# A change to a kernel

A Trainium2 kernel in raw Bass for eight cores. Each change is traced through the code before it is run; then its result is given, and at the end why.

## The inputs

From the reference program:

~~~python
kernel_name = 'mk_sandwich_d1_jaxref_2048_f50f7f'
~~~

The reference program's inputs, by name, type and shape, before any split over the cores:

~~~text
L0_attn_x: float32 [4, 4096, 2048]
L0_attn_wq: float32 [2048, 2048]
L0_attn_wk: float32 [2048, 2048]
L0_attn_wv: float32 [2048, 2048]
L0_attn_wo: float32 [2048, 2048]
L0_attn_fq1_w: float32 [128, 128]
L0_attn_fq1_b: float32 [128]
L0_attn_fq2_w: float32 [128, 128]
L0_attn_fq2_b: float32 [128]
L0_attn_fk1_w: float32 [128, 128]
L0_attn_fk1_b: float32 [128]
L0_attn_fk2_w: float32 [128, 128]
L0_attn_fk2_b: float32 [128]
L0_attn_norm_w: float32 [128]
L0_ffn_pweight: float32 [2048, 2048, 4]
L0_ffn_nweight: float32 [2048, 2048, 4]
L0_ffn_exps: float32 [4]
L0_ffn_bexps: float32 [4]
L0_ffn_mask_weight: float32 [4]
L0_ffn_scale: float32 [1]
L0_ffn_pbias: float32 [2048, 4]
L0_ffn_nbias: float32 [2048, 4]
L0_ffn_biasscale: float32 [1]
~~~

## The kernel

This version passes the check below. Parts that the changes do not touch are left out, as marked.

~~~python
import contextlib
import numpy as np
import ml_dtypes
import concourse.bass as bass
import concourse.mybir as mybir
from concourse.bass_utils import run_bass_kernel_spmd
F32 = mybir.dt.float32
BF16 = mybir.dt.bfloat16
AF = mybir.ActivationFunctionType
OP = mybir.AluOpType
AX = mybir.AxisListType
D = 2048
H = 16
DK = 128
TILE = 512
TB = 4
NIC = 16
NPS = 64
NFS = 64
# ... lines 20 to 32 left out
def background():
    at = {}
    jobs = []
    def add(s, half, job):
        at.setdefault((s, half), []).append(len(jobs))
# ... lines 38 to 48 left out
    return jobs, at
# ... lines 50 to 64 left out
for _t in range(3):
    STAGES_AT[16 * _t + 17] = [("o", _t, fb, ALL) for fb in range(4)]
for _t in range(2):
    STAGES_AT[16 * _t + 20] = [("f", _t, fb, ALL) for fb in range(4)]
END_STAGES = ([("f", 2, fb, ALL) for fb in range(3)] + [("o", 3, fb, ALL) for fb in range(4)] +
              [("f", 2, 3, ALL)] +
              [("f", 3, fb, pair) for pair in ((0, 1), (2, 3)) for fb in range(4)])
# ... lines 72 to 75 left out
def ring_plan():
# ... lines 77 to 88 left out
    def stage(name, t, fb):
        for ic in range(16):
            plan.append((name, fb * 16 + ic, False))
    for f in range(NFS):
        t, h = f // H, f % H
        g, tb = v_part(f + 64)
# ... lines 95 to 107 left out
        for (name, n, fb, tbs) in STAGES_AT.get(f, []):
            stage(name, n, fb)
            ends[name, n, fb, tbs[0]] = len(plan)
    for (name, n, fb, tbs) in END_STAGES:
        stage(name, n, fb)
        ends[name, n, fb, tbs[0]] = len(plan)
# ... lines 114 to 124 left out
def build():
# ... lines 126 to 134 left out
    fb_d = din("fb", [128, 4])
    pb_d = din("pbk", [128, 512])
    normw_d = din("normw", [128, 1])
    coef_d = din("coef", [128, 10])
    bexps_d = din("bexps", [128, 4])
    pbias_d = din("pbias", [128, 64])
    nbias_d = din("nbias", [128, 64])
    out_d = nc.dram_tensor("out", [2048, D], F32, kind="ExternalOutput").ap()
    sc_w = {n: nc.dram_tensor("sc_w" + n, [64, 128, 1024], BF16, kind="Internal").ap()
            for n in "kqvof"}
# ... lines 145 to 151 stand in the diff
            return stack.enter_context(nc.sbuf_tensor(name, shape, dt))
        def sem(name):
            return stack.enter_context(nc.semaphore(name))
        ln_h = [sbuf("ln_h0", [128, NIC * TILE], BF16), sbuf("ln_h1", [128, NIC * TILE], BF16)]
        ln_l = [sbuf("ln_l0", [128, NIC * TILE], BF16), sbuf("ln_l1", [128, NIC * TILE], BF16)]
        obuf = sbuf("obuf", [128, TB * D])
        abuf = sbuf("abuf", [128, TB * D])
        xs = sbuf("xs", [128, D])
# ... lines 160 to 162 left out
        st_f = sbuf("st_f", [128, H * DK])
# ... lines 164 to 168 left out
        kqf = sbuf("kqf", [128, 512])
        on = sbuf("on", [128, 512])
        k_h = sbuf("k_h", [128, 512], BF16)
# ... lines 172 to 174 left out
        kp_h = sbuf("kp_h", [128, 512], BF16)
        kp_l = sbuf("kp_l", [128, 512], BF16)
        qp_h = sbuf("qp_h", [128, 512], BF16)
        qp_l = sbuf("qp_l", [128, 512], BF16)
        kt_h = sbuf("kt_h", [128, 512], BF16)
        kt_l = sbuf("kt_l", [128, 512], BF16)
        sm_h = sbuf("sm_h", [128, 512], BF16)
        sm_l = sbuf("sm_l", [128, 512], BF16)
        fmw_h = sbuf("fmw_h", [128, 512], BF16)
        fmw_l = sbuf("fmw_l", [128, 512], BF16)
# ... lines 185 to 191 stand in the diff
        gn_r = sbuf("gn_r", [128, 4])
        cc = sbuf("cc", [128, 10])
        ncc = sbuf("ncc", [128, 4])
# ... lines 195 to 201 stand in the diff
        def row4(tb):
            return slice(tb * D, (tb + 1) * D)
        def result_of(name, n, tb):
            if name == "f" and n == 2:
                return (ln_h, ln_l)[tb // 2][1][:, (tb % 2) * 4096:(tb % 2 + 1) * 4096].bitcast(F32)
# ... lines 207 to 212 stand in the diff
        b16hl = [xs[:, 240 + 8 * i:248 + 8 * i].bitcast(BF16) for i in range(2)]
        outb = abuf[:, 6144:7168].bitcast(BF16), abuf[:, 6144:8192].bitcast(BF16)
        def acc_of(j):
            return on[:] if j < JOBS_AT[64, 0][0] else abuf[:, 7168:7680]
        PK = stack.enter_context(nc.psum_tensor("pk", [128, 512], F32))
        PQ = stack.enter_context(nc.psum_tensor("pq", [128, 512], F32))
        PV = stack.enter_context(nc.psum_tensor("pv", [128, 512], F32))
        PF = [stack.enter_context(nc.psum_tensor(f"pf{i}", [128, 512], F32)) for i in range(2)]
        PX = stack.enter_context(nc.psum_tensor("px", [128, 512], F32))
        PO = stack.enter_context(nc.psum_tensor("po", [128, 512], F32))
        PS = stack.enter_context(nc.psum_tensor("ps", [128, 512], F32))
        VP = (PV, PQ, PO, PS)
        WB = ((PK, PQ, PV, PS), (PF[0], PF[1], PX, PO))
        EA, EB = (PQ, PV, PF[0], PK), (PF[1], PX, PS, PO)
        END_BANKS = ((PS, PK, PQ, PV), (PK, PQ, PV, PF[0]), (PK, PF[1], PX, PS),
                     EA, EB, EA, EB, EA) + ((PQ, PV), (PO, PS)) * 4
        TR = (PF[0], PF[1], PX, PF[0])
        ld_c = sem("ld_c")
        ld_x0 = [sem(f"ld_first{i}") for i in range(4)]
        ld_b = sem("ld_b")
        ld_x = [sem(f"ld_x{i}") for i in range(2)]
        ld_id = sem("ld_id")
        ld_xs = sem("ld_xs")
        ld_xr = [sem(f"ld_xr{i}") for i in range(4)]
        ld_st = [sem(f"ld_st{i}") for i in range(3)]
# ... lines 238 to 243 stand in the diff
        st_x2 = [sem(f"st_x2_{i}") for i in range(4)]
        st_out = sem("st_out")
        fm_sc = sem("fm_sc")
        fm_hi = sem("fm_hi")
        fm_lo = sem("fm_lo")
        co_sig = sem("co_sig")
        bi_clip = sem("bi_clip")
        bi_act = sem("bi_act")
# ... lines 252 to 274 left out
        ks_hi = sem("ks_hi")
        ks_lo = sem("ks_lo")
        qs_hi = sem("qs_hi")
        qs_lo = sem("qs_lo")
        fm_mm = sem("fm_mm")
        fm_b = sem("fm_b")
        fm_x = sem("fm_x")
        kps_hi = sem("kps_hi")
# ... lines 283 to 289 stand in the diff
        sta = sem("sta")
        sts_hi = sem("sts_hi")
        sts_lo = sem("sts_lo")
        sc_mm = sem("sc_mm")
        sc_m = sem("sc_m")
        sc_hi = sem("sc_hi")
        sc_lo = sem("sc_lo")
        o_mm = sem("o_mm")
        o_sq = sem("o_sq")
# ... lines 299 to 305 stand in the diff
        def stage(u):
            return abuf[:, (u % 3) * 2048:(u % 3 + 1) * 2048]
        def job_stage(u):
            buf = STAGING[u][0]
            return stage(buf) if buf < 3 else obuf[:, (buf - 1) * 2048:buf * 2048]
        def piece(n):
            return ring[:, (n % R) * 1024:(n % R + 1) * 1024]
        def map_index(f, q):
            return 64 + 2 * f + q
# ... lines 315 to 352 left out
        def _(gpsimd):
            def load_ahead(t, tb):
                src = xp_d if t < 4 else xo_d
                row = (t % 4) * TILE + tb * 128
                gpsimd.wait_ge(ln_tr, 16 * (t - 1) + 8 + 4 * (tb + 1))
                gpsimd.dma_start(obuf[:, (tb % 2) * D:(tb % 2 + 1) * D],
                                 src[row:row + 128, :]).then_inc(ld_x[tb % 2], 16)
# ... lines 360 to 386 left out
            def load_xs(src, t, tb):
                row = t * TILE + tb * 128
                gpsimd.dma_start(xs[:], src[row:row + 128, :]).then_inc(ld_xs, 16)
            n_self = 0
            def store_pieces(first, last):
                nonlocal n_self
# ... lines 393 to 398 left out
            for dst, src in ((bpr, pbias_d), (bnr, nbias_d), (bex, bexps_d)):
                gpsimd.dma_start(dst, src).then_inc(ld_b, 16)
            load_job(0)
            for s in range(-3, 64):
                t, h = s // H, s % H
# ... lines 404 to 423 left out
            for f in range(NFS):
                t, h = f // H, f % H
                for half in range(2):
# ... lines 427 to 430 left out
                    if t >= 1 and hs in N2_AT:
# ... lines 432 to 434 left out
                        row = (t - 1) * TILE + tb * 128
# ... lines 436 to 442 left out
                    if 1 <= t <= 2 and hs in N4_AT:
# ... lines 444 to 446 left out
                        row = (t - 1) * TILE + tb * 128
# ... lines 448 to 466 left out
            for tb in range(4):
                if tb in (1, 2):
                    gpsimd.wait_ge(o_mm, (0, 60, 64)[tb])
                if tb == 3:
                    gpsimd.wait_ge(sta, 128)
                row = 3 * TILE + tb * 128
                gpsimd.dma_start(xr[tb], xo_d[row:row + 128, :]).then_inc(ld_xr[tb], 16)
            for tb in range(4):
                gpsimd.wait_ge(x2_ok, 13 + tb)
                gpsimd.wait_ge(st_x2[tb], 16 * 3)
                row = 2 * TILE + tb * 128
                gpsimd.dma_start(xr[tb], sc_x2[row:row + 128, :]).then_inc(ld_xr[tb], 16)
            for n in range(2, 4):
                for tb in range(4):
                    gpsimd.wait_ge(y_ok, 4 * n + tb + 1)
                    row = n * TILE + tb * 128
                    gpsimd.dma_start(out_d[row:row + 128, :], result_of("f", n, tb)
                                     ).then_inc(st_out, 16)
        @block.tensor
        def _(tensor):
            rn = 0
# ... lines 488 to 494 stand in the diff
                tensor.matmul(out, lT_hi, r_lo, start=False, stop=False)
                return tensor.matmul(out, lT_lo, r_hi, start=False, stop=stop)
            def take(name, pid):
                nonlocal rn
                n = rn
                rn += 1
                assert PLAN[n][0:2] == (name, pid)
                if SELF[n]:
# ... lines 503 to 505 left out
                return piece(n)
            def transposes(src, parity_before):
                nonlocal n_ln
                base = n_ln
                tensor.wait_ge(ln_x, base // 4 + 1)
                tensor.wait_ge(fm_x, n_map)
                tensor.wait_ge(ln_lo, base)
                if parity_before and copied > 0:
                    tensor.wait_ge(wt_ev, copied)
# ... lines 515 to 521 stand in the diff
                        at = (grp * 4 + j) * 128
                        e = tensor.transpose(TR[grp][:, j * 128:(j + 1) * 128],
                                             src[:, at:at + 128], id128f[:])
                    e.then_inc(ln_tr, 1)
                n_ln += 4
            def ln_of(t):
                return ln_h[t % 2], ln_l[t % 2]
            def values_part(s, window):
                g, q = v_part(s)
# ... lines 531 to 535 left out
                for j in range(4):
                    ic = 4 * q + j
                    w = take("v", (g % 4) * 16 + ic)
                    for tb in range(4):
                        at = slice(ic * TILE + tb * 128, ic * TILE + (tb + 1) * 128)
                        e = mm3(VP[tb][:], lh[:, at], ll[:, at], w[:, 0:512], w[:, 512:1024],
                                ic == 0, ic == 15)
# ... lines 543 to 545 left out
            def projection(bank, w, j, lh, ll):
                for i in range(4):
                    ic = 4 * j + i
                    at = slice(ic * TILE, (ic + 1) * TILE)
                    e = mm3(bank[:], w[:, i * 256:i * 256 + 128], w[:, i * 256 + 128:i * 256 + 256],
                            lh[:, at], ll[:, at], ic == 0, ic == 15)
                e.then_inc(rg_use, 1)
            def map_early(g):
                nonlocal n_map
                tensor.wait_ge(ks_lo, g + 1)
                tensor.wait_ge(fm_x, n_map)
                tensor.wait_ge(ln_lo, n_ln)
                for c in range(4):
                    at = slice(c * 128, (c + 1) * 128)
                    e = mm3(PF[c // 2][:, (c % 2) * 256:(c % 2 + 1) * 256],
                            k_h[:, at], k_l[:, at], fmw_h[:, 256:512], fmw_l[:, 256:512],
# ... lines 562 to 564 left out
            def state_early(g):
                nonlocal n_kv
                vg = g // 4
                tensor.wait_ge(kts_lo, g + 1)
                tensor.wait_ge(vp_lo, 4 * (vg + 1))
                tensor.wait_ge(sta, g)
                tensor.wait_ge(ln_lo, n_ln)
                vh, vl = vb_h[vg % 2], vb_l[vg % 2]
                for tb in range(4):
                    col = slice(tb * 512 + (g % 4) * 128, tb * 512 + (g % 4 + 1) * 128)
                    at = slice(tb * 128, (tb + 1) * 128)
                    e = mm3(PX[:, 0:128], kt_h[:, at], kt_l[:, at], vh[:, col], vl[:, col],
                            tb == 0, tb == 3)
                e.then_inc(kv_mm, 1)
# ... lines 579 to 583 left out
            for s in range(-3, NPS + 1):
                t, h = s // H, s % H
# ... lines 586 to 595 left out
            def feature_map(q, s_h, s_l):
                nonlocal n_map
                tensor.wait_ge(fm_x, n_map)
                tensor.wait_ge(ln_lo, n_ln)
                for i in range(2):
                    at = slice((2 - 2 * q + i) * 128, (3 - 2 * q + i) * 128)
                    e = mm3(PF[i][:], fmw_h[:, at], fmw_l[:, at], s_h[:], s_l[:], True, True)
# ... lines 603 to 607 left out
                    transposes(abuf[:, tb * D:(tb + 1) * D], True)
                if t < 3 and hs in T1_AT:
                    transposes(xs, True)
            def stage_matmuls(name, n, fb, tbs, banks):
                nonlocal copied
                ah, al = (o_h, o_l) if name == "o" else ln_of(min(n, 2))
                if name == "f":
                    for i in range(len(tbs)):
                        tensor.matmul(banks[i][:], ones2[:], bias2[:, fb * 512:(fb + 1) * 512],
# ... lines 617 to 624 stand in the diff
                                w[:, 512:1024], ic == 0 and name == "o", ic == 15)
                    e.then_inc(rg_use, 1)
                copied += len(tbs)
            def stages(f):
                for (name, n, fb, tbs) in STAGES_AT.get(f, []):
                    if fb == 0:
                        tensor.wait_ge(ks_lo, 65 + f)
                        tensor.wait_ge(qs_lo, 1 + f)
                        tensor.wait_ge(vf_lo, f)
                        tensor.wait_ge(sc_m, f)
# ... lines 635 to 641 stand in the diff
                    if name == "f" and fb == 0:
                        tensor.wait_ge(ln_lo, n_ln)
                        tensor.wait_ge(ld_bias, 16)
# ... lines 645 to 670 stand in the diff
                        mm3(PO[:, at], qp_h[:, at], qp_l[:, at], sc_h[:, at], sc_l[:, at],
                            j == 0, False)
                        e = mm3(PO[:, at], sm_h[:, at], sm_l[:, at], vh[:, col], vl[:, col],
                                False, j == 3)
                    e.then_inc(o_mm, 1)
            def rest(f):
                nonlocal n_kv
                if f < NFS:
                    tensor.wait_ge(ks_lo, 64 + f + 1)
                    feature_map(0, k_h, k_l)
                if 1 <= f <= NFS:
# ... lines 682 to 684 left out
                    tensor.wait_ge(kps_lo, i + 1)
                    tensor.wait_ge(qps_lo, i + 1)
                    tensor.wait_ge(sc_m, i)
                    if f == NFS:
                        tensor.wait_ge(wt_ev, COPIED["f", 2, 0, 0])
                    if i == 0:
                        tensor.wait_ge(vp_lo, 68)
                    for j in range(4):
                        at = slice(j * 128, (j + 1) * 128)
# ... lines 694 to 700 stand in the diff
                    vh, vl = vb_h[vg % 2], vb_l[vg % 2]
                    for j in range(4):
                        at = slice(j * 128, (j + 1) * 128)
                        col = slice(j * 512 + (g % 4) * 128, j * 512 + (g % 4 + 1) * 128)
                        e = mm3(PX[:, at], kt_h[:, at], kt_l[:, at], vh[:, col], vl[:, col],
# ... lines 706 to 717 stand in the diff
                has_v = 1 <= f <= 60
                lh, ll = ln_of(t)
                vlh, vll = ln_of(vg // 4)
                def values(ic):
                    w = take("v", (vg % 4) * 16 + ic)
                    at = slice(ic * TILE + vtb * 128, ic * TILE + (vtb + 1) * 128)
                    mm3(PV[:], vlh[:, at], vll[:, at], w[:, 0:512], w[:, 512:1024],
                        ic == 0, ic == 15).then_inc(rg_use, 1)
# ... lines 726 to 758 left out
            def next_stage():
                (name, n, fb, tbs), banks = next(e_banks)
                stage_matmuls(name, n, fb, tbs, banks)
# ... lines 762 to 770 left out
            tensor.wait_ge(fm_x, n_map)
            next_stage()
            middle(65)
            tensor.wait_ge(wt_ev, COPIED["f", 2, 1, 0])
            tensor.wait_ge(sta, n_kv)
            tensor.wait_ge(sc_m, 64)
            next_stage()
            rest(65)
# ... lines 779 to 785 stand in the diff
                next_stage()
            tensor.wait_ge(wt_ev, COPIED["o", 3, 2, 3])
            next_stage()
            for tb in range(4):
                transposes(obuf[:, row4(tb)], True)
            tensor.wait_ge(ln_lo, n_ln)
            before = [COPIED["f", 2, 3, 3]] * 2 + [COPIED["f", 3, fb, pair + 1]
                                                   for pair in (0, 2) for fb in range(4)]
# ... lines 794 to 797 left out
        def _(scalar):
# ... lines 799 to 802 left out
            scalar.dma_start(id128f[:], id128f_d).then_inc(ld_id, 16)
            for dst, src in ((trimask[:], trimask_d), (fmb[:], fb_d),
                             (kqf[:], fm_d), (bkp[:], pb_d), (nw_sb[:], normw_d),
                             (cc[:], coef_d)):
                scalar.dma_start(dst, src).then_inc(ld_c, 16)
            def root():
                nonlocal n_root
# ... lines 810 to 813 left out
            def norm_high(t, tb):
                nonlocal n_ln
                dst = ln_h[t % 2].rearrange("p (ic tt) -> p ic tt", ic=NIC)
                for grp in range(4):
                    n_ln += 1
                    scalar.wait_ge(ln_tr, n_ln)
                    scalar.copy(dst[:, grp * 4:(grp + 1) * 4, tb * 128:(tb + 1) * 128],
                                TR[grp].rearrange("p (j c) -> p j c", j=4)).then_inc(ln_hi, 1)
            def piece_high(n):
                nonlocal n_self
                u = n_self // 4
                name = PLAN[n][0]
                src = stage(u)[:, (n_self % 4) * 512:(n_self % 4 + 1) * 512]
# ... lines 827 to 831 left out
                if name == "k":
                    scalar.copy(piece(n).rearrange("p (i hl o) -> p i hl o", i=4, hl=2)[:, :, 0, :],
                                src.rearrange("p (i o) -> p i o", i=4)).then_inc(rg_hi, 1)
                else:
                    scalar.copy(piece(n)[:, 0:512], src).then_inc(rg_hi, 1)
                n_self += 1
            def job_start(j):
                nonlocal n_sig
# ... lines 840 to 851 left out
                if kind == "q":
                    scalar.copy(outb[1].rearrange("p (g hl o) -> p g hl o", g=16, hl=2)[:, :, 0, :],
# ... lines 854 to 859 left out
            def job_finish(j):
                if JOBS[j][0] == "f":
# ... lines 862 to 864 left out
                    scalar.copy(outb[0][:, 0:512], acc_of(j)).then_inc(bg_hi, 1)
# ... lines 866 to 875 left out
            def map_first(i, q):
                scalar.wait_ge(fm_mm, i + 1)
                scalar.wait_ge(fm_x, i)
# ... lines 879 to 889 left out
            scalar.copy(fmw_h[:], kqf[:]).then_inc(fm_hi, 1)
            for s in range(-3, NPS + 1):
                t, h = s // H, s % H
# ... lines 893 to 898 left out
                if q == 3:
                    scalar.wait_ge(rg_use, ENDS["vp", s])
                    if g >= 2:
                        scalar.wait_ge(kv_mm, 4 * g - 4)
                    for tb in range(4):
                        scalar.copy(vb_h[g % 2][:, tb * 512:(tb + 1) * 512], VP[tb][:]
                                    ).then_inc(vp_hi, 1)
                if s >= 1:
                    scalar.wait_ge(fm_x, s)
                    if s >= 2:
                        scalar.wait_ge(kv_mm, s - 1)
                    scalar.copy(kt_h[:], kqf[:]).then_inc(kts_hi, 1)
# ... lines 911 to 922 left out
                if 0 <= s < NPS:
                    scalar.wait_ge(rg_use, ENDS["k", s])
                    scalar.copy(k_h[:], PK[:]).then_inc(ks_hi, 1)
# ... lines 926 to 941 left out
                    norm_high(t + 1, T1_AT[hs])
            def copies(name, n, fb, tbs, banks):
                scalar.wait_ge(rg_use, ENDS[name, n, fb, tbs[0]])
                for i, tb in enumerate(tbs):
                    scalar.copy(result_of(name, n, tb)[:, fb * 512:(fb + 1) * 512],
                                banks[i][:]).then_inc(wt_ev, 1)
            def middle(f):
                if 1 <= f <= NFS:
# ... lines 950 to 957 stand in the diff
                    scalar.wait_ge(sc_lo, i + 1)
                    scalar.activation(on[:], PO[:], AF.Square, bias=0.0, scale=1.0
                                      ).then_inc(o_sq, 1)
                if 1 <= f <= NFS:
                    if f > 1:
                        scalar.wait_ge(o_mm, f - 1)
                    scalar.copy(qp_h[:], kqf[:]).then_inc(qps_hi, 1)
                if 2 <= f <= NFS + 1:
                    scalar.wait_ge(o_var, f - 1)
# ... lines 967 to 978 stand in the diff
                    scalar.wait_ge(sta, 64 + i + 1)
                    if i > 0:
                        scalar.wait_ge(o_mm, i)
# ... lines 982 to 992 stand in the diff
                window(t, 2 * h)
                token_roots(t, 2 * h)
                if f < 16:
                    jobs_at(64 + f, 0)
                scalar.wait_ge(rg_use, ENDS["k", 64 + f] - (2 if 1 <= f <= 60 else 0))
                scalar.copy(k_h[:], PK[:]).then_inc(ks_hi, 1)
                if f < 16:
                    jobs_end(64 + f, 0)
# ... lines 1001 to 1005 left out
                if 1 <= f <= 60:
# ... lines 1007 to 1010 left out
                    else:
                        scalar.wait_ge(kv_mm, 4 * vg - 4)
                    scalar.copy(vb_h[vg % 2][:, vtb * 512:(vtb + 1) * 512], PV[:]
                                ).then_inc(vf_hi, 1)
                scalar.wait_ge(rg_use, ENDS["q", 64 + f])
                scalar.copy(q_h[:], PQ[:]).then_inc(qs_hi, 1)
# ... lines 1017 to 1019 left out
                for (name, n, fb, tbs) in STAGES_AT.get(f, []):
                    if name == "o" and fb == 0:
# ... lines 1022 to 1025 left out
                    copies(name, n, fb, tbs, WB[fb % 2])
# ... lines 1027 to 1048 left out
        def _(vector):
# ... lines 1050 to 1057 left out
            def low(dst, bank, hi):
                return vector.scalar_tensor_tensor(dst, bank, 1.0, hi, OP.mult, OP.subtract)
            def statistics(src):
                nonlocal n_root
                n_root += 1
                for j in range(4):
                    vector.bn_stats(mv[:, j * 6:(j + 1) * 6], src[:, j * 512:(j + 1) * 512])
                vector.drain()
                vector.bn_aggr(stat[:], mv[:])
                vector.drain()
                vector.tensor_scalar(rstd[:], stat[:, 1:2], EPS, None, OP.add)
# ... lines 1069 to 1072 left out
            def normalise(blk):
                return vector.tensor_scalar(blk, blk, stat[:, 0:1], rstd[:, 0:1],
                                            OP.subtract, OP.mult)
            def norm_low(t, tb):
                nonlocal n_ln
                at = (slice(None), slice(None), slice(tb * 128, (tb + 1) * 128))
                hi = ln_h[t % 2].rearrange("p (ic tt) -> p ic tt", ic=NIC)[at]
                lo = ln_l[t % 2].rearrange("p (ic tt) -> p ic tt", ic=NIC)[at]
                for grp in range(4):
                    n_ln += 1
                    vector.wait_ge(ln_hi, n_ln)
                    low(lo[:, grp * 4:(grp + 1) * 4, :],
                        TR[grp].rearrange("p (j c) -> p j c", j=4),
                        hi[:, grp * 4:(grp + 1) * 4, :]).then_inc(ln_lo, 1)
            def piece_low(n):
                nonlocal n_self
                src = stage(n_self // 4)[:, (n_self % 4) * 512:(n_self % 4 + 1) * 512]
                n_self += 1
                vector.wait_ge(rg_hi, n_self)
                if PLAN[n][0] == "k":
                    p4 = piece(n).rearrange("p (i hl o) -> p i hl o", i=4, hl=2)
                    vector.tensor_tensor(p4[:, :, 1, :], src.rearrange("p (i o) -> p i o", i=4),
                                         p4[:, :, 0, :], OP.subtract).then_inc(rg_lo, 1)
                else:
                    vector.tensor_tensor(piece(n)[:, 512:1024], src, piece(n)[:, 0:512],
                                         OP.subtract).then_inc(rg_lo, 1)
            def job_start(j):
                nonlocal n_sig
                kind, i = JOBS[j]
                u = LOAD0[j]
                if kind == "f":
                    acc = acc_of(j)
                    vector.drain()
                    for k in range(2):
                        n_sig += 1
                        vector.wait_ge(bg_sig, n_sig)
                        for n in range(4):
                            src = job_stage(u + k)[:, n * 512:(n + 1) * 512]
                            if k == 0 and n == 0:
                                vector.tensor_scalar(acc, src, cc[:, 0:1], None, OP.mult)
                            else:
                                vector.scalar_tensor_tensor(
                                    acc, src, (cc, ncc)[k][:, n:n + 1], acc, OP.mult, OP.add)
# ... lines 1116 to 1124 left out
                if kind == "q":
                    vector.tensor_tensor(o4[:, :, 1, :], s3, o4[:, :, 0, :], OP.subtract)
                else:
                    vector.scalar_tensor_tensor(o4[:, :, 1, :], s3, nw_sb[:, 0:1],
                                                o4[:, :, 0, :], OP.mult, OP.subtract)
                vector.drain().then_inc(bg_free, 1)
                vector.drain().then_inc(bg_lo, 1)
            def job_finish(j):
                if JOBS[j][0] == "f":
                    vector.wait_ge(bg_hi, j + 1)
                    vector.tensor_tensor(outb[0][:, 512:1024], acc_of(j), outb[0][:, 0:512],
                                         OP.subtract).then_inc(bg_lo, 1)
# ... lines 1137 to 1146 left out
            def coefficients():
                vector.wait_ge(co_sig, 1)
                vector.tensor_tensor(cc[:, 0:4], cc[:, 0:4], cc[:, 4:8], OP.mult)
                vector.drain()
                vector.tensor_scalar(cc[:, 0:4], cc[:, 0:4], cc[:, 8:9], None, OP.mult)
                vector.drain()
                vector.tensor_scalar(ncc[:], cc[:, 0:4], -1.0, None, OP.mult)
                vector.wait_ge(ld_b, 16 * 3)
                vector.tensor_tensor(bnr, bpr, bnr, OP.subtract)
                vector.drain()
                d4 = bnr.rearrange("p (j n) -> p n j", n=4)
                vector.tensor_scalar(b16, d4[:, 0, :], bex[:, 0:1], None, OP.mult)
                vector.drain()
                for n in range(1, 4):
                    vector.scalar_tensor_tensor(b16, d4[:, n, :], bex[:, n:n + 1], b16,
                                                OP.mult, OP.add)
# ... lines 1163 to 1173 left out
                vector.tensor_tensor(b16, cnt, sgn, OP.mult)
                vector.tensor_scalar(cc[:, 9:10], cc[:, 9:10], 1.0 / 15.0, None, OP.mult)
                vector.drain()
                vector.tensor_scalar(b16, b16, cc[:, 9:10], None, OP.mult)
# ... lines 1178 to 1180 left out
                vector.tensor_tensor(b16hl[1], b16, b16hl[0], OP.subtract)
# ... lines 1182 to 1195 left out
            vector.tensor_scalar(kqf[:, 0:128], kqf[:, 0:128], SCALE, None, OP.mult)
            vector.tensor_scalar(fmb[:, 0:1], fmb[:, 0:1], SCALE, None, OP.mult)
            vector.drain().then_inc(fm_sc, 1)
            vector.wait_ge(fm_hi, 1)
            vector.tensor_tensor(fmw_l[:], kqf[:], fmw_h[:], OP.subtract).then_inc(fm_lo, 1)
            def add_state_early(g):
                sl = slice((g % H) * DK, (g % H + 1) * DK)
                vector.wait_ge(kv_mm, g + 1)
                vector.tensor_tensor(st_f[:, sl], st_f[:, sl], PX[:, 0:128], OP.add
                                     ).then_inc(sta, 1)
            for s in range(-3, NPS + 1):
                t, h = s // H, s % H
# ... lines 1208 to 1213 left out
                if q == 3:
                    for tb in range(4):
                        at = slice(tb * 512, (tb + 1) * 512)
                        vector.wait_ge(vp_hi, 4 * g + tb + 1)
                        low(vb_l[g % 2][:, at], VP[tb][:], vb_h[g % 2][:, at]).then_inc(vp_lo, 1)
                if s >= 1:
                    vector.wait_ge(fm_mm, s)
                    for b in range(2):
# ... lines 1222 to 1224 left out
                        vector.tensor_tensor(
                            kqf[:, b * 256:(b + 1) * 256].rearrange("p (c d) -> p c d", c=2),
                            f4[:, :, 0, :], f4[:, :, 1, :], OP.mult)
                        vector.drain()
                    vector.drain().then_inc(fm_x, 1)
                    vector.wait_ge(kts_hi, s)
                    vector.tensor_tensor(kt_l[:], kqf[:], kt_h[:], OP.subtract
                                         ).then_inc(kts_lo, 1)
# ... lines 1233 to 1239 left out
                if 0 <= s < NPS:
                    vector.wait_ge(ks_hi, s + 1)
                    low(k_l[:], PK[:], k_h[:]).then_inc(ks_lo, 1)
# ... lines 1243 to 1245 left out
                    if h in P1_AT:
                        tb = P1_AT[h]
                        blk = obuf[:, (tb % 2) * D:(tb % 2 + 1) * D]
                        vector.wait_ge(ld_x[tb % 2], 16 * (2 * t + tb // 2 + 1))
                        statistics(blk)
                        normalise(blk)
                        vector.drain().then_inc(ln_x, 1)
            def next_xs():
# ... lines 1254 to 1264 stand in the diff
                vector.wait_ge(ln_sd, n_root)
                vector.reciprocal(rstd[:], rstd[:])
                vector.drain()
# ... lines 1268 to 1278 stand in the diff
            def token_norms(t, hs):
                if t >= 1 and hs in N2_AT:
                    tb = N2_AT[hs]
                    next_xs()
                    add_norm("o", t - 1, tb, xs[:], abuf[:, row4(tb)])
                    vector.drain().then_inc(x2_ok, 1)
                if t >= 1 and hs in N3_AT:
                    tb = N3_AT[hs]
# ... lines 1287 to 1306 left out
            def product(i, q):
                vector.wait_ge(fm_b, i - 63)
                vector.drain()
                vector.scalar_tensor_tensor(kqf[:], PF[1][:], fmb[:, 3 - 2 * q:4 - 2 * q], f1b[:],
                                            OP.add, OP.mult)
                vector.drain().then_inc(fm_x, 1)
            def product(i, q):
                vector.wait_ge(fm_b, i - 63)
                vector.drain()
                vector.scalar_tensor_tensor(kqf[:], PF[1][:], fmb[:, 3 - 2 * q:4 - 2 * q], f1b[:],
                                            OP.add, OP.mult)
                vector.drain().then_inc(fm_x, 1)
            def middle(f):
                if f == 0:
# ... lines 1321 to 1330 stand in the diff
                                         AX.X, OP.add)
                    vector.drain()
                    vector.tensor_scalar(gn_r[:], gn_s[:], 1.0 / DK, EPS, OP.mult, OP.add)
                    vector.drain().then_inc(o_var, 1)
                if 1 <= f <= NFS:
                    vector.wait_ge(qps_hi, f)
                    vector.tensor_tensor(qp_l[:], kqf[:], qp_h[:], OP.subtract
                                         ).then_inc(qps_lo, 1)
                if 2 <= f <= NFS + 1:
                    vector.wait_ge(o_sd, f - 1)
                    vector.reciprocal(gn_r[:], gn_r[:])
                    vector.drain()
                    vector.tensor_tensor(on.rearrange("p (c e) -> p c e", e=128),
                                         PO.rearrange("p (c e) -> p c e", e=128),
                                         gn_r[:].unsqueeze(2).to_broadcast([128, 4, 128]),
# ... lines 1346 to 1351 stand in the diff
                    i = f - 1
                    sl = slice((i % H) * DK, (i % H + 1) * DK)
                    vector.tensor_copy(sc_f[:, 0:128], st_f[:, sl])
                    vector.wait_ge(kv_mm, 64 + i + 1)
                    for j in range(4):
                        before = st_f[:, sl] if j == 0 else sc_f[:, j * 128:(j + 1) * 128]
                        after = st_f[:, sl] if j == 3 else sc_f[:, (j + 1) * 128:(j + 2) * 128]
                        vector.tensor_tensor(after, before, PX[:, j * 128:(j + 1) * 128], OP.add)
                        vector.drain()
                    vector.drain().then_inc(sta, 1)
                if f < NFS:
                    vector.wait_ge(kps_hi, f + 1)
                    vector.tensor_tensor(kp_l[:], kqf[:], kp_h[:], OP.subtract
                                         ).then_inc(kps_lo, 1)
# ... lines 1366 to 1374 stand in the diff
                                         ).then_inc(sts_lo, 1)
# ... lines 1376 to 1386 stand in the diff
                window(t, 2 * h)
                token_norms(t, 2 * h)
                if f < 16:
                    jobs_at(64 + f, 0)
                vector.wait_ge(ks_hi, 64 + f + 1)
                low(k_l[:], PK[:], k_h[:]).then_inc(ks_lo, 1)
                if f < 16:
                    jobs_end(64 + f, 0)
# ... lines 1395 to 1399 left out
                if 1 <= f <= 60:
                    at = slice(vtb * 512, (vtb + 1) * 512)
                    vector.wait_ge(vf_hi, f)
                    low(vb_l[vg % 2][:, at], PV[:], vb_h[vg % 2][:, at]).then_inc(vf_lo, 1)
                vector.wait_ge(qs_hi, f + 1)
                low(q_l[:], PQ[:], q_h[:]).then_inc(qs_lo, 1)
# ... lines 1406 to 1419 left out
            for tb in range(4):
# ... lines 1421 to 1425 left out
                vector.tensor_scalar(obuf[:, row4(tb)], blk, stat[:, 0:1], rstd[:, 0:1],
                                     OP.subtract, OP.mult)
# ... lines 1428 to 1442 left out
def by_head(w):
    return np.ascontiguousarray(
        w.reshape(16, 128, 4, 4, 128).transpose(0, 2, 4, 3, 1)).reshape(64, 128, 512)
def by_block(w):
    return np.ascontiguousarray(
        w.reshape(4, 512, 16, 128).transpose(0, 2, 3, 1)).reshape(64, 128, 512)
def bits_by_block(w):
    return np.ascontiguousarray(
        w.reshape(4, 512, 16, 128, 4).transpose(0, 2, 3, 4, 1)).reshape(64, 128, 2048)
def kernel(**inputs):
    a = {k: np.asarray(v, dtype=np.float32) for k, v in inputs.items()}
    x = np.ascontiguousarray(a["L0_attn_x"])
    nc = build()
    zeros = np.zeros((2048, D), np.float32)
    def rows(v):
        return np.ascontiguousarray(np.broadcast_to(v.reshape(1, -1), (128, v.size)))
    fk_bias = np.concatenate([a["L0_attn_fk1_b"], a["L0_attn_fk2_b"]] * 2)
    common = {
# ... lines 1461 to 1466 left out
        "fm": np.ascontiguousarray(np.concatenate(
            [a[f"L0_attn_{n}_w"].T for n in ("fq1", "fq2", "fk1", "fk2")], axis=1)),
        "fb": np.ascontiguousarray(np.stack(
            [a[f"L0_attn_{n}_b"] for n in ("fq1", "fq2", "fk1", "fk2")], axis=1)),
        "pbk": rows(fk_bias),
        "normw": np.ascontiguousarray(a["L0_attn_norm_w"].reshape(128, 1)),
        "coef": rows(np.concatenate([a["L0_ffn_mask_weight"], a["L0_ffn_exps"],
                                     a["L0_ffn_scale"], a["L0_ffn_biasscale"]])),
        "bexps": rows(a["L0_ffn_bexps"]),
        "pbias": np.ascontiguousarray(a["L0_ffn_pbias"].reshape(128, 64)),
        "nbias": np.ascontiguousarray(a["L0_ffn_nbias"].reshape(128, 64)),
    }
    in_maps = []
    for c in range(8):
        b, hf = c // 2, c % 2
        m = dict(common)
        m["xo"] = np.ascontiguousarray(x[b, hf * 2048:(hf + 1) * 2048])
        m["xp"] = zeros if hf == 0 else np.ascontiguousarray(x[b, 0:2048])
        in_maps.append(m)
    res = run_bass_kernel_spmd(nc, in_maps, core_ids=list(range(8)))
    out = np.empty((4, 4096, D), np.float32)
# ... lines 1488 to 1491 left out
~~~

## The check

Each version is built for the chip and then run in the instruction-level simulator with its race detector on. The run must end, and the outputs must be finite and agree with the reference within bounds. A version can fail by a data race, a semaphore race, a deadlock, NaN or inf, wrong values, a read of memory that it has not written, or a refusal by the build. The simulator fills memory that was never written with NaN and refuses most reads of bytes that still belong to an earlier tile.

## Change 1, to the kernel above

~~~diff
--- before.py
+++ after.py
@@ -145,7 +145,7 @@
     sc_bias = nc.dram_tensor("sc_bias", [2, D], BF16, kind="Internal").ap()
     sc_x2 = nc.dram_tensor("sc_x2", [2048, D], F32, kind="Internal").ap()
     id128f_d = nc.inline_tensor(np.eye(128, dtype=np.float32), name="id128f").ap()
-    trimask_d = nc.inline_tensor(np.tile(np.triu(np.ones((128, 128))), (1, 4)).astype(
+    trimask_d = nc.inline_tensor(np.triu(np.ones((128, 128))).astype(
         ml_dtypes.bfloat16), name="trimask").ap()
     with contextlib.ExitStack() as stack:
         def sbuf(name, shape, dt=F32):
@@ -185,7 +185,7 @@
         fmb = sbuf("fmb", [128, 4])
         nw_sb = sbuf("nw_sb", [128, 1])
         mv = sbuf("mv", [128, 24])
-        mvs = {"o": sbuf("mvo", [128, 96]), "f": sbuf("mvf", [128, 96])}
+        mvs = sbuf("mvs", [128, 96])
         stat = sbuf("stat", [128, 2])
         rstd = sbuf("rstd", [128, 1])
         gn_s = sbuf("gn_s", [128, 4])
@@ -195,7 +195,9 @@
         bias2 = sbuf("bias2", [2, D], BF16)
         ones2 = sbuf("ones2", [2, 128], BF16)
         id128f = sbuf("id128f_s", [128, 128])
-        trimask = sbuf("trimask_s", [128, 512], BF16)
+        trimask = sbuf("trimask_s", [128, 128], BF16)
+        on_h = sbuf("on_h", [128, 512], BF16)
+        on_l = sbuf("on_l", [128, 512], BF16)
         o_h = obuf[:, 0:4096].bitcast(BF16)
         o_l = obuf[:, 4096:8192].bitcast(BF16)
         xr = [xs[:], vb[:, 0:4096].bitcast(F32), vb[:, 4096:8192].bitcast(F32), st_f[:]]
@@ -207,6 +209,9 @@
             if name == "f" and n == 3:
                 return obuf[:, row4(tb)]
             return abuf[:, row4(tb)]
+        mv_end = k_h[:, 0:192].bitcast(F32)
+        def mv_of(name, n, tb):
+            return (mv_end if name == "f" and n >= 2 else mvs)[:, tb * 24:(tb + 1) * 24]
         bkp = sc_f
         bpr, bnr, bex = xs[:, 0:64], xs[:, 64:128], xs[:, 128:132]
         b16, b16a, sgn, cnt = (xs[:, 160 + 16 * i:176 + 16 * i] for i in range(4))
@@ -238,6 +243,8 @@
         ld_r = [sem(f"ld_r{i}") for i in range(R)]
         ld_bg = [sem(f"ld_bg{i}") for i in range(5)]
         ld_bias = sem("ld_bias")
+        ld_kt = sem("ld_kt")
+        ld_o = [sem(f"ld_o{i}") for i in range(2)]
         st_r = [sem(f"st_r{i}") for i in range(R)]
         st_bg = sem("st_bg")
         st_bias = sem("st_bias")
@@ -283,7 +290,6 @@
         kps_lo = sem("kps_lo")
         qps_hi = sem("qps_hi")
         qps_lo = sem("qps_lo")
-        kt_tr = sem("kt_tr")
         kts_hi = sem("kts_hi")
         kts_lo = sem("kts_lo")
         kv_mm = sem("kv_mm")
@@ -299,7 +305,6 @@
         o_var = sem("o_var")
         o_sd = sem("o_sd")
         o_n = sem("o_n")
-        o_tr = sem("o_tr")
         os_hi = sem("os_hi")
         os_lo = sem("os_lo")
         block = stack.enter_context(nc.Block())
@@ -488,7 +493,6 @@
             n_ln = 0
             n_map = 0
             n_kv = 0
-            n_kt = 0
             copied = 0
             def mm3(out, lT_hi, lT_lo, r_hi, r_lo, start, stop):
                 tensor.matmul(out, lT_hi, r_hi, start=start, stop=False)
@@ -515,7 +519,6 @@
                 for grp in range(4):
                     if grp == 2:
                         tensor.wait_ge(sta, n_kv)
-                        tensor.wait_ge(kts_lo, n_kt)
                     if grp == 3:
                         tensor.wait_ge(ln_lo, base + 1)
                     for j in range(4):
@@ -617,8 +620,8 @@
                                       start=True, stop=False)
                 for ic in range(16):
                     w = take(name, fb * 16 + ic)
-                    if name == "o" and fb == 0 and ic == 15:
-                        tensor.wait_ge(os_lo, 16 * n + 16)
+                    if name == "o" and fb == 0 and ic in (0, 15):
+                        tensor.wait_ge(ld_o[ic % 2], 32 * (8 * n + 8))
                     for i, tb in enumerate(tbs):
                         at = slice(ic * TILE + tb * 128, ic * TILE + (tb + 1) * 128)
                         e = mm3(banks[i][:], ah[:, at], al[:, at], w[:, 0:512],
@@ -635,7 +638,7 @@
                     elif fb == 1:
                         tensor.wait_ge(fm_x, n_map)
                         tensor.wait_ge(sta, n_kv)
-                        tensor.wait_ge(os_lo, f - 1)
+                        tensor.wait_ge(o_n, f - 1)
                         tensor.wait_ge(ln_lo, n_ln)
                     else:
                         tensor.wait_ge(wt_ev, COPIED[name, n, fb - 2, 3])
@@ -645,26 +648,18 @@
                         tensor.wait_ge(ones_ok, 1)
                     stage_matmuls(name, n, fb, tbs, WB[fb % 2])
             def middle(f):
-                nonlocal n_kt
                 if f == 0:
                     state_early(63)
                 if 1 <= f <= NFS:
                     tensor.wait_ge(qs_lo, f)
                     feature_map(1, q_h, q_l)
-                    tensor.wait_ge(sta, 64 + f - 1)
-                    tensor.wait_ge(fm_x, map_index(f - 1, 0) + 1)
-                    for j in range(4):
-                        at = slice(j * 128, (j + 1) * 128)
-                        e = tensor.transpose(PX[:, at], kqf[:, at], id128f[:])
-                    e.then_inc(kt_tr, 1)
-                    n_kt = 64 + f
                 if 2 <= f <= NFS + 1:
                     i = f - 2
                     g = 64 + i
                     vh, vl = vb_h[g // 4 % 2], vb_l[g // 4 % 2]
                     tensor.wait_ge(sc_lo, i + 1)
                     tensor.wait_ge(sts_lo, i + 1)
-                    tensor.wait_ge(os_lo, i)
+                    tensor.wait_ge(o_n, i)
                     for j in range(4):
                         at = slice(j * 128, (j + 1) * 128)
                         col = slice(j * 512 + (g % 4) * 128, j * 512 + (g % 4 + 1) * 128)
@@ -694,7 +689,8 @@
                         e = mm3(PS[:, at], kp_h[:, at], kp_l[:, at], qp_h[:, at], qp_l[:, at],
                                 j == 0, j == 3)
                     e.then_inc(sc_mm, 1)
-                    tensor.wait_ge(kts_lo, g + 1)
+                    tensor.wait_ge(ld_kt, 32 * (i + 1))
+                    tensor.wait_ge(sta, 64 + i)
                     tensor.wait_ge(ln_lo, n_ln)
                     if vg > 16:
                         tensor.wait_ge(vf_lo, 4 * (vg - 16))
@@ -706,12 +702,6 @@
                                 j == 0, j == 3)
                     e.then_inc(kv_mm, 1)
                     n_kv += 1
-                if 2 <= f <= NFS + 1:
-                    tensor.wait_ge(o_n, f - 1)
-                    for j in range(4):
-                        at = slice(j * 128, (j + 1) * 128)
-                        e = tensor.transpose(PO[:, at], on[:, at], id128f[:])
-                    e.then_inc(o_tr, 1)
             for f in range(NFS):
                 t, h = f // H, f % H
                 vg, vtb = v_part(f + 64)
@@ -779,7 +769,7 @@
             tensor.wait_ge(wt_ev, COPIED["f", 2, 2, 0])
             next_stage()
             tensor.wait_ge(wt_ev, COPIED["f", 2, 2, 3])
-            tensor.wait_ge(os_lo, 64)
+            tensor.wait_ge(o_n, 64)
             next_stage()
             for fb in range(2):
                 tensor.wait_ge(wt_ev, COPIED["o", 3, fb, 3])
@@ -950,8 +940,6 @@
                     i = f - 1
                     map_first(map_index(i, 1), 1)
                     scalar.wait_ge(fm_x, map_index(i, 1) + 1)
-                    scalar.wait_ge(kt_tr, i + 1)
-                    scalar.copy(kt_h[:], PX[:]).then_inc(kts_hi, 1)
                 if 2 <= f <= NFS + 1:
                     i = f - 2
                     scalar.wait_ge(o_mm, i + 1)
@@ -967,12 +955,18 @@
                     scalar.activation(gn_r[:], gn_r[:], AF.Sqrt, bias=0.0, scale=1.0
                                       ).then_inc(o_sd, 1)
             def rest(f):
+                if 2 <= f <= NFS + 1:
+                    scalar.wait_ge(o_n, f - 1)
+                    if f > 2:
+                        scalar.wait_ge(ld_o[(f - 3) % 2], 32 * ((f - 3) // 2 + 1))
+                    scalar.copy(on_h[:], on[:]).then_inc(os_hi, 1)
                 if f < NFS:
                     i = map_index(f, 0)
                     map_first(i, 0)
                     scalar.wait_ge(fm_x, i + 1)
                     if f > 0:
                         scalar.wait_ge(sc_mm, f)
+                        scalar.wait_ge(ld_kt, 32 * f)
                     scalar.copy(kp_h[:], kqf[:]).then_inc(kps_hi, 1)
                 if 1 <= f <= NFS:
                     i = f - 1
@@ -982,11 +976,20 @@
                     scalar.copy(sc_h[:], sc_f[:]).then_inc(sts_hi, 1)
                     scalar.wait_ge(sc_m, i + 1)
                     scalar.copy(sm_h[:], on[:]).then_inc(sc_hi, 1)
+                if f < NFS:
+                    scalar.wait_ge(kps_lo, f + 1)
+                    scalar.wait_ge(kv_mm, 64 + f)
+                    for dst, src in ((kt_h, kp_h), (kt_l, kp_l)):
+                        scalar.dma_start_transpose(dst.rearrange("p (j d) -> p j d", j=4), src[:]
+                                                   ).then_inc(ld_kt, 16)
                 if 2 <= f <= NFS + 1:
                     i = f - 2
-                    scalar.wait_ge(o_tr, i + 1)
-                    scalar.copy(o_h[:, (i % H) * TILE:(i % H + 1) * TILE], PO[:]
-                                ).then_inc(os_hi, 1)
+                    at = slice((i % H) * TILE, (i % H + 1) * TILE)
+                    scalar.wait_ge(os_lo, i + 1)
+                    for dst, src in ((o_h, on_h), (o_l, on_l)):
+                        scalar.dma_start_transpose(
+                            dst[:, at].rearrange("p (j c) -> p j c", j=4), src[:]
+                        ).then_inc(ld_o[i % 2], 16)
             for f in range(NFS):
                 t, h = f // H, f % H
                 vg, vtb = v_part(f + 64)
@@ -1254,11 +1257,11 @@
                 nonlocal n_xs
                 n_xs += 1
                 vector.wait_ge(ld_xs, 16 * n_xs)
-            def finish_statistics(bank, tb):
+            def finish_statistics(parts):
                 nonlocal n_root
                 n_root += 1
                 vector.drain()
-                vector.bn_aggr(stat[:], mvs[bank][:, tb * 24:(tb + 1) * 24])
+                vector.bn_aggr(stat[:], parts)
                 vector.drain()
                 vector.tensor_scalar(rstd[:], stat[:, 1:2], EPS, None, OP.add)
                 vector.drain().then_inc(ln_var, 1)
@@ -1268,11 +1271,11 @@
             def gather(name, n, fb, tbs):
                 for tb in tbs:
                     vector.wait_ge(wt_ev, COPIED[name, n, fb, tb])
-                    vector.bn_stats(mvs[name][:, tb * 24 + fb * 6:tb * 24 + (fb + 1) * 6],
+                    vector.bn_stats(mv_of(name, n, tb)[:, fb * 6:(fb + 1) * 6],
                                     result_of(name, n, tb)[:, fb * 512:(fb + 1) * 512])
             def add_norm(name, n, tb, other, dst):
                 blk = result_of(name, n, tb)
-                finish_statistics(name, tb)
+                finish_statistics(mv_of(name, n, tb))
                 normalise(blk)
                 vector.drain()
                 return vector.tensor_tensor(dst, other, blk, OP.add)
@@ -1321,10 +1324,7 @@
                     add_state_early(63)
                 if 1 <= f <= NFS:
                     i = f - 1
-                    vector.wait_ge(kt_tr, i + 1)
                     product(map_index(i, 1), 1)
-                    vector.wait_ge(kts_hi, 64 + i + 1)
-                    low(kt_l[:], PX[:], kt_h[:]).then_inc(kts_lo, 1)
                 if 2 <= f <= NFS + 1:
                     vector.wait_ge(o_sq, f - 1)
                     vector.tensor_reduce(gn_s[:], on.rearrange("p (c e) -> p c e", e=128),
@@ -1346,6 +1346,9 @@
                                          OP.mult)
                     vector.drain().then_inc(o_n, 1)
             def rest(f):
+                if 2 <= f <= NFS + 1:
+                    vector.wait_ge(os_hi, f - 1)
+                    vector.tensor_tensor(on_l[:], on[:], on_h[:], OP.subtract).then_inc(os_lo, 1)
                 if f < NFS:
                     product(map_index(f, 0), 0)
                 if 1 <= f <= NFS:
@@ -1366,9 +1369,11 @@
                 if 1 <= f <= NFS:
                     i = f - 1
                     vector.wait_ge(sc_mm, i + 1)
-                    if i > 0:
-                        vector.wait_ge(o_tr, i)
-                    vector.tensor_tensor(on[:], PS[:], trimask[:], OP.mult)
+                    vector.drain()
+                    vector.tensor_tensor(on.rearrange("p (c e) -> p c e", e=128),
+                                         PS.rearrange("p (c e) -> p c e", e=128),
+                                         trimask[:].unsqueeze(1).to_broadcast([128, 4, 128]),
+                                         OP.mult)
                     vector.drain().then_inc(sc_m, 1)
                     vector.wait_ge(sts_hi, i + 1)
                     vector.tensor_tensor(sc_l[:], sc_f[:], sc_h[:], OP.subtract
@@ -1376,11 +1381,6 @@
                     vector.wait_ge(sc_hi, i + 1)
                     vector.tensor_tensor(sm_l[:], on[:], sm_h[:], OP.subtract
                                          ).then_inc(sc_lo, 1)
-                if 2 <= f <= NFS + 1:
-                    i = f - 2
-                    at = slice((i % H) * TILE, (i % H + 1) * TILE)
-                    vector.wait_ge(os_hi, i + 1)
-                    low(o_l[:, at], PO[:], o_h[:, at]).then_inc(os_lo, 1)
             for f in range(NFS):
                 t, h = f // H, f % H
                 vg, vtb = v_part(f + 64)
~~~

### Trace

1. The diff, in order.
- `trimask_d` and `trimask` shrink to [128,128]; `mvs` becomes one [128,96] tile; `on_h`, `on_l` [128,512] BF16 are new.
- `mv_end` aliases `k_h[:, 0:192]`; `mv_of` selects between the two.
- `ld_kt` and `ld_o[2]` are added; `kt_tr` and `o_tr` go.
- Tensor: both PE transpose blocks (`kqf` to PX, `on` to PO) go; `os_lo` waits become `o_n`; the "o" stage waits on `ld_o`; the kv matmul waits on `ld_kt` and `sta`.
- Scalar: the PX and PO copies go; it copies `on_h` and issues `dma_start_transpose` for `kt_h/kt_l` and `o_h/o_l`.
- Vector: `low` from PX and PO goes; `on_l` comes from a subtract; the mask broadcasts; statistics use `mv_of`.

2. Space. Added: 2 × 1024 B. Removed: 768 B (`trimask`) and 384 B (`mvs`). Net growth is 896 B per partition. The ring depth R is left out, so no total can be formed.

3. `mv_end`: 192 BF16 columns are 384 B, or 96 F32, and tb = 3 ends at column 96. Can "f" 2 statistics overwrite `k_h` while it is needed? The last `scalar.copy(k_h[:], PK[:])` is f = 63, and its last PE reader is `feature_map(0, k_h, k_l)` in `rest(63)`. "f" 2 belongs to `END_STAGES`, after the f loop. `gather` waits for `wt_ev`, which scalar raises after `rg_use` from later matmuls. The Trainium skill's TensorE page states that matmuls complete in program order, so those reads are over. `middle(64)` uses `q_h`. This alias is safe.

4. Shared `mvs`: "o" 0 is gathered at f = 17 and "f" 0 at f = 20. The "f" matmuls need the normalised result of every "o" row, so vector has already run `add_norm("o", ...)`. "f" 0 is consumed within t = 1 (f up to 31, under `1 <= t <= 2`), before "o" 1 at f = 33. "o" 2 at f = 49 is consumed in t = 3. At the end "o" 3 uses `mvs` while "f" 2 and 3 use `mv_end`. "f" 2 and "f" 3 shared one tile by the same index before the change too, and their end order is unchanged by the diff. No overlap shows.

5. The `kt` path at f = 0. Vector writes `kp_l` after `kps_hi` 1 and raises `kps_lo` to 1. Scalar waits `kps_lo` 1 and `kv_mm` 64; `state_early(63)` in `middle(0)` supplies the 64th. That matmul had waited `kts_lo` 64, so the early writes of `kt_h` and `kt_l` precede the DMA. Two transposes take `ld_kt` to 32. In `rest(1)`, i = 0, tensor waits `ld_kt` 32 and reads. At f = 63 scalar waits `kv_mm` 127; `rest(63)` with i = 62 gives 64 + 63 = 127. `rest(64)` waits 32 × 64 = 2048, the total of 64 pairs.

6. Can pairs mix on `ld_kt`? The Trainium skill's DMA page warns that several transfers in flight on one semaphore can satisfy a partial count. Waits are only at whole pairs, and pair f is issued after `kv_mm` 64+f and after scalar's own `wait_ge(ld_kt, 32 * f)`. No later pair can fill an earlier count.

7. Reuse of `kp_h` and `kp_l` while the DMA reads them: scalar waits `ld_kt` 32f before the `kp_h` copy; vector writes `kp_l` only after `kps_hi` f+1, which follows that wait. Covered. In the f loop `kqf` lost its PE reader; the remaining readers there are scalar's copies, which vector observes through `kps_hi` and `qps_hi`, and vector itself, with a drain in `product`.

8. PX. The removed block carried `sta 64+f-1` and `fm_x`. The kv matmul now has `sta 64+i`, which protects the previous add. In `transposes`, group 2 still waits `sta n_kv`; no kt copy reads PX any more. After a stage used PX at f-1, does anything order the next kv write after scalar's copies? `qps_lo i+1` follows scalar's `middle(f)`, later in its stream than the copies at f-1. That closes it.

9. PO. Its last reader is the vector multiply raising `o_n`; the Square read precedes it through `o_var` and `o_sd`. `middle(f)` waits `o_n` i: at f = 3, i = 1, the value from `middle(2)`. Stage fb 1 waits `o_n f-1`, from `middle(f)`. Whether the copies out of PO precede the next PO write rests partly on lines left out; the old `os_lo i` came from `rest(f-1)`, before those copies in scalar's printed order if `rest` precedes them, so it gave no more.

10. `on`. `rest(f)` on vector waits `os_hi f-1`, subtracts, and drains before the mask overwrites `on`. Scalar's `on_h` read is finished by `os_hi`. The later Square write waits `sc_lo i+1`. The mask operand is [128,4,128] with a stride of 0, with PSUM as the only other input, which is legal for VectorE.

11. The "o" stage: is head 1 read at ic = 1 before its wait at ic = 15? At n = 0, ic 0 waits `ld_o[0]` 256, which needs heads 0, 2, ..., 14. Head 14 is issued only after its `on_h` copy, which waited `ld_o[1]` for head 13: f = 16, (13)%2 = 1, 32 × 7. Odd heads through 13 therefore landed, and ic 15 waits for the eighth. For n = 3 both waits are 1024, 32 heads per parity × 32. The chain closes the suspicion.

12. Overwrite of `o_h` by head 16: its DMA is in `rest(18)`. Scalar's `copies("o", 0, 3, ...)` at f = 17 waits the `rg_use` end of the last "o" block, so the PE reads are finished before that issue. `on_h` and `on_l` are rewritten only after `ld_o` of the previous head, directly or through `os_hi`.

13. Deadlock: scalar's new wait on `kv_mm` 64+f follows its existing wait on `sta 64+i+1`, which for f ≥ 1 already implies it. `os_lo i+1` comes from the first vector line of `rest`. `rest(65)` on tensor is empty, and "o" 3 comes after it. No cycle.

14. DMA transpose rules: the Trainium skill asks for HWDGE, an SBUF destination, a 2-byte dtype, a partition count that is a multiple of 16, and 32-byte alignment. ACT issues BF16 from 128 partitions; slots step 1024 B. Base alignment of `on_h` is the allocator's. All transposes are one ACT stream, so no second stream corrupts them. Row j*128+p landing at `[p, j, :]` matches the old per-block PE transposes.

15. Weighing: no printed line leaves an access open. The riskiest is the odd-head read of `o_h`, closed by `scalar.wait_ge(ld_o[(f - 3) % 2], ...)`. Residual doubt lies in the space total and the builder's acceptance of the 3-D transpose destination. The forecast is a pass.

Verdict before the run: it passes the check (chance of passing: 80 in 100).

### Result

The version passed the check. It also gave the right result on a Trainium2 chip.

## Why change 1 passed

A near version failed with a data race:

~~~text
RaceCondition: Single-core race (core 0)
READ(obuf) without proper synchronization with prior op WRITE(obuf) that updates ld_o to 2000, but this READ only waited on ld_o >= 1984. The prior op is SDMA packets on HWDGE queue of Activation (qActDynamicHW) engines 0,1,2,3,4,5,6,7,8,9,10,11,12,13,14,15 (#259 on engine 0).
Prior Instruction I-43131 : ACT DmaTransposeAnt out=[dt.bfloat16@obuf_set+7168:[[16384, 128], [128, 4], [1, 128]]] in=[dt.bfloat16@on_h_set:[[512, 128], [1, 512]]] tile_src_rows=16 tile_src_cols=128  update:S[ld_o]+=16
[cut]
~~~

From that version to this one:

~~~diff
--- before.py
+++ after.py
@@ -245,5 +245,5 @@
         ld_bias = sem("ld_bias")
         ld_kt = sem("ld_kt")
-        ld_o = sem("ld_o")
+        ld_o = [sem(f"ld_o{i}") for i in range(2)]
         st_r = [sem(f"st_r{i}") for i in range(R)]
         st_bg = sem("st_bg")
@@ -621,6 +621,6 @@
                 for ic in range(16):
                     w = take(name, fb * 16 + ic)
-                    if name == "o" and fb == 0 and ic == 15:
-                        tensor.wait_ge(ld_o, 32 * (16 * n + 16))
+                    if name == "o" and fb == 0 and ic in (0, 15):
+                        tensor.wait_ge(ld_o[ic % 2], 32 * (8 * n + 8))
                     for i, tb in enumerate(tbs):
                         at = slice(ic * TILE + tb * 128, ic * TILE + (tb + 1) * 128)
@@ -959,5 +959,5 @@
                     scalar.wait_ge(o_n, f - 1)
                     if f > 2:
-                        scalar.wait_ge(ld_o, 32 * (f - 2))
+                        scalar.wait_ge(ld_o[(f - 3) % 2], 32 * ((f - 3) // 2 + 1))
                     scalar.copy(on_h[:], on[:]).then_inc(os_hi, 1)
                 if f < NFS:
@@ -990,5 +990,5 @@
                         scalar.dma_start_transpose(
                             dst[:, at].rearrange("p (j c) -> p j c", j=4), src[:]
-                        ).then_inc(ld_o, 16)
+                        ).then_inc(ld_o[i % 2], 16)
             for f in range(NFS):
                 t, h = f // H, f % H
~~~

The place most exposed is the first block of the last "o" stage, which reads all sixteen slots of `o_h` and `o_l` that ACT's transposes fill. The tensor engine reaches it after `tensor.wait_ge(sc_m, 64)`; `tensor.wait_ge(o_n, 64)` stands only before the second block. Vector raises `sc_m` to 64 in `rest(64)`, after its wait for `os_hi` 63, and scalar raised that only after its own `ld_o` wait at f = 64.

In the near version that wait was `32 * (f - 2)` = 1984: heads 0 to 61. The tensor engine's own wait on `ld_o` stood at `ic == 15`. The message's write is at `obuf_set+7168`, slot 7168/512 = 14, and takes `ld_o` to 1984 + 16 = 2000: head 62, the `o_h` half. The printed part of the message does not name the reader; the code leaves only the matmuls at ic = 14 of that block, because every later read of the slot follows the wait at ic 15.

The passing lines wait at `ic in (0, 15)`. At ic 0, `ld_o[0]` must reach 32 × (8 × 3 + 8) = 1024, all 32 even heads through 62. Head 62's `on_h` copy at f = 64 had waited `ld_o[1]` for 32 × 31 = 992, odd heads through 61. Head 63 is awaited at ic 15.

The deciding rule is in the message: a wait for less than the count the write brings does not order a read after that write. The Trainium skill's DMA page agrees that only the full completion count means landed data.

The trace in hindsight. The forecast was right. Step 11 decided it: even heads by the wait at ic 0, odd ones through the previous head's `on_h` wait, and 1024 at n = 3. It puts its question about odd heads; the near version broke on even head 62, which the same step covers. Steps 2, 4 and 9 rested partly on left-out lines, and step 14 left the base alignment to the allocator. The result settles the doubts of step 15: the space fits and the builder accepts the 3-D transpose destination. The chip run also gave the right result.

To carry over. When engine copies of a buffer become DMA transposes, recount for every slot read, the last but one included, which completion count the reader has waited for, directly or through other engines, before its first read.
